# A change to a kernel

A Trainium2 kernel in raw Bass. Each change is traced through the code before it is run; then its result is given, and at the end why.

## The inputs

From the reference program:

~~~python
kernel_name = 'mk_seq_postln_d1_jaxref_r4_309a5f'
~~~

The reference program's inputs, by name, type and shape:

~~~text
L0_attn_x: float32 [8, 512, 256]
L0_attn_in_proj_w: float32 [512, 256]
L0_attn_in_proj_b: float32 [512]
L0_attn_conv_w: float32 [256, 1, 4]
L0_attn_conv_b: float32 [256]
L0_attn_bc_w: float32 [32, 256]
L0_attn_bc_b: float32 [32]
L0_attn_dt_w: float32 [256, 256]
L0_attn_dt_b: float32 [256]
L0_attn_A_log: float32 [256, 16]
L0_attn_D: float32 [256]
L0_attn_out_w: float32 [256, 256]
L0_attn_out_b: float32 [256]
L0_attn_ln_g: float32 [256]
L0_attn_ln_b: float32 [256]
L0_ffn_router_weight: float32 [8, 256]
L0_ffn_router_bias: float32 [8]
L0_ffn_gate_up_proj: float32 [8, 1024, 256]
L0_ffn_gate_up_proj_bias: float32 [8, 1024]
L0_ffn_down_proj: float32 [8, 256, 512]
L0_ffn_down_proj_bias: float32 [8, 256]
~~~

## The kernel

This version passes the check below. Parts that the changes do not touch are left out, as marked.

~~~python
from contextlib import ExitStack
import numpy as np
import concourse.bass as bass
from concourse import mybir
F32 = mybir.dt.float32
F32R = mybir.dt.float32r
BF16 = mybir.dt.bfloat16
U32 = mybir.dt.uint32
I32 = mybir.dt.int32
ALU = mybir.AluOpType
ACT = mybir.ActivationFunctionType
AX = mybir.AxisListType
P = 128
SEQS, LEN, D = 8, 512, 256
TOKENS = SEQS * LEN
STATE, TAPS = 16, 4
HALVES = D // P
CHPG = P // STATE
GROUPS = D // CHPG
QUADS = GROUPS // 4
SLOTS = GROUPS // 2
TT = LEN // P
EPS = 1e-5
E, TOPK, INNER = 8, 4, 512
ALPHA, LIMIT = 1.702, 7.0
TILE = 512
SUBS = TILE // P
# ... lines 28 to 31 left out
KD = D // P
W_GU, W_D, W_B = KD * 2 * INNER, CH * D, 2 * CH + D
W_ALL = W_GU + W_D + W_B
class Seq:
    def __init__(self, half, off):
        self.off, self.half = off, half
        self.n = 2 * half + off
        self.p = off % 2
        self.use = half + off // 2
    def at(self, d):
        return Seq(self.half, self.off + d)
class Round:
    FIRST, LAST = -1, SEQS + 1
    LOOP = range(3, SEQS - 1)
    def __init__(self, seq, like):
        self.s, self.like = seq, like
        self.a = like + 1 < SEQS
        self.b = 0 <= like < SEQS
        self.c = 0 <= like - 1 < SEQS
        self.d = 0 <= like - 2 < SEQS
        self.next_b = 0 <= like + 1 < SEQS
        self.e = 0 <= like - 3 < SEQS - 1
        self.last = like == Round.LAST
    def blocks(self):
        d, a, c = self.d, self.a, self.c
        return (["tr0", "tr1", "rt"] * d + ["in0", "in1", "cv0"] * a + ["cnt"] * d + ["cv1"] * a + ["o0", "o1"] * c
                + ["dt0", "dt1", "bb", "cc", "in2", "in3"] * a)
    def block(self, name):
        before = sum(len(Round(Seq(0, i), i).blocks()) for i in range(Round.FIRST, self.like))
        k = before + self.blocks().index(name)
        per = len(self.blocks()) // 2
        return k % 2, k // 2 + 1 + (0 if isinstance(self.s.half, int) else per * (self.s.n - self.like))
def rounds(eng):
    lo, hi = Round.LOOP.start, Round.LOOP.stop
    for i in range(Round.FIRST, lo):
        yield Round(Seq(0, i), i)
    with eng.Fori(lo // 2, hi // 2) as half:
        for off in range(2):
            yield Round(Seq(half, lo % 2 + off), lo + off)
    for i in range(hi, Round.LAST + 1):
        yield Round(Seq(0, i), i)
def constants():
# ... lines 74 to 81 stand in the diff
    e = np.arange(E)
    c["lower"] = np.broadcast_to(e[None, :] < e[:, None], (P, E, E))
    c["upper"] = np.broadcast_to(e[None, :] > e[:, None], (P, E, E))
    c["slot"] = np.broadcast_to(np.arange(TOPK)[:, None], (P, TOPK, E))
    c["queue"] = np.broadcast_to(e * QUEUE, (P, E))
    c["token"] = p[:, None] + P * np.arange(TT)[None, :]
# ... lines 88 to 91 left out
PLANNED = TILES + 2
CONSTANTS = constants()
class Steps:
    def __init__(self, eng, sem, use, per):
        self.eng, self.sem, self.base, self.per, self.k = eng, sem, use * per, per, 0
    def then(self, ins):
        self.k += 1
        ins.then_inc(self.sem, 1)
        self.eng.wait_ge(self.sem, self.base + self.k)
    def step(self, ins):
        self.k += 1
        k = self.k
        ins.then_inc(self.sem, 1)
        yield
        self.eng.wait_ge(self.sem, self.base + k)
def weave(*chains):
    chains = list(chains)
    while chains:
        for c in list(chains):
            if next(c, "end") == "end":
# ... lines 112 to 119 stand in the diff
        build(nc, ctx, ins, out)
def build(nc, ctx, ins, out):
    def sem(name):
        return ctx.enter_context(nc.semaphore(name))
    def sb(name, *shape, dt=F32, at=ctx):
        return at.enter_context(nc.sbuf_tensor(name, [P, *shape], dt))
    def part(tensor, at, *shape):
        n = int(np.prod(shape))
        letters = "abc"[:len(shape)]
        text = f"p ({' '.join(letters)}) -> p {' '.join(letters)}"
        return tensor[:, at:at + n].rearrange(text, **dict(zip(letters, shape)))
    def ps(name, cols, at=ctx):
# ... lines 132 to 137 stand in the diff
    out_rows = out.rearrange("s (t p) d -> s p t d", p=P)
    base = sb("base", E)
# ... lines 140 to 149 stand in the diff
    row_i = sb("row_i", PLANNED, dt=I32)
    base_i = sb("base_i", E, dt=I32)
    pairs_i = sb("pairs_i", 1, dt=I32)
    first_raw = sb("first_raw", W_ALL)
    first_wh = sb("first_wh", NWE, dt=F32R)
    first_wl = sb("first_wl", NWE, dt=F32R)
# ... lines 156 to 195 stand in the diff
    neg_mean = sb("neg_mean", 2, TT, at=one)
    rstd = sb("rstd", 2, TT, at=one)
    rows = [sb("rows0", TT, ROW, at=one), first_rows]
    x1t = sb("x1t", KD, LEN, at=one)
# ... lines 200 to 208 left out
    spot = sb("spot", TT, TOPK, E, at=one)
    spot_sum = sb("spot_sum", TT, TOPK, at=one)
# ... lines 211 to 229 stand in the diff
    s_left = sem("s_left")
    s_scat = [sem(f"s_scat{i}") for i in range(2)]
# ... lines 232 to 243 stand in the diff
            eng.wait_ge(s, n)
# ... lines 245 to 250 stand in the diff
        bank, n = r.block(name)
        eng.wait_ge(bank_full[bank], n)
        return p_bank[bank], bank_read[bank]
    c_tile, past = part(flat(expo[:, :, :]), 0, PLANNED, E), part(flat(expo[:, :, :]), PLANNED * E, 2, PLANNED, E)
# ... lines 255 to 260 left out
    s_rows = [sem(f"s_rows{i}") for i in range(2)]
    s_tr, s_tok, s_share = sem("s_tr"), sem("s_tok"), sem("s_share")
    s_ends = sem("s_ends")
    s_tload, s_plan, s_tables, s_pad = sem("s_tload"), sem("s_plan"), sem("s_tables"), sem("s_pad")
    s_w = [sem(f"s_w{i}") for i in range(2)]
    s_wh, s_wl, s_bias = sem("s_wh"), sem("s_wl"), sem("s_bias")
# ... lines 267 to 271 left out
    def plan(dve):
# ... lines 273 to 283 left out
        for i, edge in enumerate((upto, first)):
            last = dve.tensor_tensor(past[:, i, :, :], edge[:, :].unsqueeze(1).broadcast_to([P, PLANNED, E]),
# ... lines 286 to 310 left out
        at = slice(part * GU // 2, (part + 1) * GU // 2) if part < 2 else slice(GU, NWE)
# ... lines 312 to 314 left out
        at = slice(0, GU) if part == 0 else slice(GU, NWE)
# ... lines 316 to 330 left out
    def write_spare_rows(sp):
        sp.dma_start(queues[E * QUEUE:, :].rearrange("(p a) c -> p a c", a=SUBS), pad[:, :, :]).then_inc(s_pad, 16)
        sp.dma_start(total[TOKENS:, :].rearrange("(p a) d -> p a d", a=SUBS), pad[:, :, 0:D]).then_inc(s_pad, 16)
    def write_ends(sp, some):
        for e in some:
            row = sp.value_load(base_i[0:1, e:e + 1], min_val=e * QUEUE, max_val=e * QUEUE + TOKENS)
# ... lines 337 to 363 stand in the diff
                src, n = r.block(f"in{h}")
                pe.wait_ge(bank_read[src], n)
            b, _ = r.block(f"cv{h}")
            for j in some:
                mm = pe.matmul(p_bank[b][:, :], taps[:, TAPS * h + j, :], xpad[:, h, j:j + LEN],
# ... lines 369 to 397 stand in the diff
            if j == 0:
                after(pe, s_skip, 2 * s.n + half - 1)
            for c in range(4):
                mm = pe.matmul(p_y[half][32 * c:32 * c + 32, :], gather[:, j, :], read[quad % 2][:, c, :],
                               start=(j == 0), stop=(j == 3))
            mm.then_inc(s_quad, 1)
        def project_out(r, b):
# ... lines 405 to 419 stand in the diff
            s = r.s.at(-2)
            pe.wait_ge(s_x1, s.n + 1)
            for t in range(TT):
                mm = pe.transpose(bank[:, t * P:(t + 1) * P], rows[s.p][:, t, k * P:(k + 1) * P], ident[:, :])
            mm.then_inc(done, 1)
        def route(r):
            bank, done = block(r, "rt")
            for k in range(KD):
                src, n = r.block(f"tr{k}")
                pe.wait_ge(bank_read[src], n)
            for t in range(TT):
                for k in range(KD):
                    mm = pe.matmul(bank[:, t * E:(t + 1) * E], x1t[:, k, t * P:(t + 1) * P], wr[:, k, :],
                                   start=(k == 0), stop=(k == KD - 1))
            mm.then_inc(done, 1)
        def count(r):
            bank, done = block(r, "cnt")
# ... lines 437 to 439 left out
            for t in range(TT):
                n = TT - t
                mm = pe.matmul(bank[:, (t + 1) * E:(TT + 1) * E], ones[:, :],
                               chosen[:, t:t + 1, :].broadcast_to([P, n, E]), start=False, stop=(t == TT - 1),
                               skip_group_check=True)
# ... lines 445 to 454 stand in the diff
                    sum_states(r.s, t // 2 - 2)
                if r.d and t == 0:
# ... lines 457 to 467 left out
                if r.a and t in (4, 5):
                    half = TAPS // 2 * (t - 4)
                    convolve(r, 1, range(half, half + TAPS // 2))
                if r.c and t in (6, 7):
# ... lines 472 to 492 stand in the diff
            if m == 2:
                after(act, s_y, s.n - 1)
            to = xpad[:, m, TAPS - 1:TAPS - 1 + LEN] if m < 2 else sg[s.p][:, m - 2, :]
            act.activation(to, bank[:, :], ACT.Identity, bias=b_in[:, m:m + 1]).then_inc(done, 1)
        def store_conv(r, h):
            s = r.s.at(1)
            bank, done = full(act, r, f"cv{h}")
            after(act, s_skip, 2 * (s.n - 1))
            act.activation(xc[s.p][:, h, :], bank[:, :], ACT.Identity, bias=b_conv[:, h:h + 1]).then_inc(done, 1)
        def silu(r):
            s = r.s.at(1)
            for name in ("cv0", "cv1"):
                bank, n = r.block(name)
                act.wait_ge(bank_read[bank], n)
            act.activation(flat(xc[s.p][:, :, :]), flat(xc[s.p][:, :, :]), ACT.Silu).then_inc(s_silu, 1)
        def silu_gate(r):
            s = r.s.at(1)
            for name in ("in2", "in3"):
# ... lines 511 to 524 stand in the diff
            s = r.s.at(1)
            bank, n = r.block("dt1")
            act.wait_ge(bank_read[bank], n)
            act.activation(flat(expo[:, :, :]), flat(expo[:, :, :]), ACT.Exp, scale=-1.0).then_inc(s_exp, 1)
            act.wait_ge(s_exp, s.n + 1)
            if r.d:
                full(act, r, "rt")
            act.activation(flat(logp[:, :, :]), flat(expo[:, :, :]), ACT.Ln, bias=1.0).then_inc(s_log, 1)
# ... lines 533 to 562 stand in the diff
            act.dma_start(x[:, :, :], ins["x"][bass.ds(s.n, 1), :, :].rearrange("s (t p) d -> (s p) t d", p=P))\
               .then_inc(s_x, 16)
        def start_total(r):
            s = r.s.at(-1)
            act.wait_ge(s_x1, s.n + 1)
            act.dma_start(total_rows[bass.ds(s.n, 1), :, :, :].rearrange("s p t d -> (s p) t d"),
                          rows[s.p][:, :, 0:D]).then_inc(s_total[s.p], 16)
        def apply_norm(s, which, to, done):
            act.wait_ge(s_rstd, 4 * s.n + 2 * which + 2)
            for t in range(TT):
                last = act.activation(to[:, t, 0:D], z[:, t, :], ACT.Identity, bias=neg_mean[:, which, t:t + 1],
                                      scale=rstd[:, which, t:t + 1])
            last.then_inc(done, 1)
# ... lines 576 to 579 left out
        def store_x1t(r, k):
            bank, done = full(act, r, f"tr{k}")
            act.wait_ge(s_sum, SEQS if not r.a else r.s.n + 1)
            act.activation(x1t[:, k, :], bank[:, :], ACT.Copy).then_inc(done, 1)
        def router_exp(r):
            s = r.s.at(-2)
            act.wait_ge(s_rexp, 2 * s.n + 1)
# ... lines 587 to 608 stand in the diff
                    decays(r.s, t + 1)
                if r.like == Round.FIRST and t == SLOTS - 1:
                    act.wait_ge(s_set_dve, SET_DVE)
                if r.next_b and t == SLOTS - 1:
# ... lines 613 to 630 left out
                    load_x(r)
                if r.c and t == 14:
# ... lines 633 to 690 stand in the diff
            dve.tensor_scalar(flat(rest[:, :, :]), flat(expo[:, :, :]), 1.0, -1.0, ALU.add, ALU.add).then_inc(s_rest0, 1)
            dve.wait_ge(s_log, s.n + 1)
            dve.tensor_tensor(flat(relu[:, :, :]), flat(relu[:, :, :]), flat(logp[:, :, :]), ALU.add).then_inc(s_sum, 1)
            dve.wait_ge(s_rest0, s.n + 1)
            dve.tensor_tensor(flat(rest[:, :, :]), flat(expo[:, :, :]), flat(rest[:, :, :]), ALU.subtract)\
               .then_inc(s_rest, 1)
        def scan_inputs(r):
            s = r.s.at(1)
            dve.wait_ge(s_sum, s.n + 1)
# ... lines 700 to 729 stand in the diff
               .then_inc(s_skip, 1)
# ... lines 731 to 742 stand in the diff
            if b == 0:
                dve.wait_ge(s_x, 16 * (s.n + 1))
            dve.tensor_tensor(flat(z[:, 2 * b:2 * b + 2, :]), bank[:, :], flat(x[:, 2 * b:2 * b + 2, :]), ALU.add)\
               .then_inc(done, 1)
        def statistics(s, which):
            for t in range(TT):
                last = dve.bn_stats(stats[:, which, t, :], z[:, t, :])
            last.then_inc(s_stats, 1)
        def moments(s, which):
            steps = Steps(dve, s_norm, 2 * s.n + which, NORM_STEPS)
            dve.wait_ge(s_stats, 2 * s.n + which + 1)
            dve.memset(scrap[:, 0:1], 0.0)
            for t in range(TT):
                last = dve.bn_aggr(mv[:, which, t, :], stats[:, which, t, :])
            yield from steps.step(last)
            dve.tensor_scalar(mv[:, which, :, 1], mv[:, which, :, 1], EPS, None, ALU.add)
            yield from steps.step(dve.tensor_scalar(neg_mean[:, which, :], mv[:, which, :, 0], -1.0, None, ALU.mult))
            assert steps.k == steps.per, steps.k
# ... lines 761 to 772 left out
        def rank_experts(r, steps):
            s = r.s.at(-2)
            bank, done = full(dve, r, "rt")
            dve.tensor_tensor(lg[:, :, :], bank[:, 0:TT * E].rearrange("p (t e) -> p t e", e=E),
                              b_router[:, :].unsqueeze(1).broadcast_to([P, TT, E]), ALU.add).then_inc(done, 1)
            b, n = r.block("rt")
            dve.wait_ge(bank_read[b], n)
            other = lg[:, :, :].unsqueeze(2).broadcast_to([P, TT, E, E])
            own = lg[:, :, :].unsqueeze(3).broadcast_to([P, TT, E, E])
            dve.tensor_tensor(cmp[:, 0, :, :, :], other, own, ALU.is_ge)
            yield from steps.step(dve.tensor_tensor(cmp[:, 1, :, :, :], other, own, ALU.is_gt))
            dve.tensor_tensor(cmp[:, 0, :, :, :], cmp[:, 0, :, :, :], lower[:, :, :].unsqueeze(1).broadcast_to([P, TT, E, E]), ALU.mult)
            yield from steps.step(dve.tensor_tensor(cmp[:, 1, :, :, :], cmp[:, 1, :, :, :], upper[:, :, :].unsqueeze(1).broadcast_to([P, TT, E, E]), ALU.mult))
            yield from steps.step(dve.tensor_tensor(cmp[:, 0, :, :, :], cmp[:, 0, :, :, :], cmp[:, 1, :, :, :], ALU.add))
            dve.tensor_reduce(top[:, :], lg[:, :, :], AX.X, ALU.max)
            yield from steps.step(dve.tensor_reduce(rank[:, :, :], cmp[:, 0, :, :, :], AX.X, ALU.add))
            dve.tensor_scalar(chosen[:, 0:TT, :], rank[:, :, :], float(TOPK), None, ALU.is_lt).then_inc(s_chosen, 1)
            dve.tensor_tensor(ex[:, :, :], lg[:, :, :], top[:, :].unsqueeze(2).broadcast_to([P, TT, E]), ALU.subtract)\
               .then_inc(s_rexp, 1)
# ... lines 792 to 802 left out
        def take_counts(r, steps):
            bank, done = full(dve, r, "cnt")
            steps.then(dve.tensor_tensor(place[:, :, :], bank[:, 0:TT * E].rearrange("p (t e) -> p t e", e=E),
                                         base[:, :].unsqueeze(1).broadcast_to([P, TT, E]), ALU.add))
            dve.tensor_tensor(base[:, :], base[:, :], bank[:, TT * E:(TT + 1) * E], ALU.add).then_inc(done, 1)
        def places(r, steps):
            s = r.s.at(-2)
            yield from steps.step(dve.tensor_tensor(spot[:, :, :, :], rank[:, :, :].unsqueeze(2).broadcast_to([P, TT, TOPK, E]),
                                         slot[:, :, :].unsqueeze(1).broadcast_to([P, TT, TOPK, E]), ALU.is_equal))
# ... lines 812 to 845 stand in the diff
                    b, n = r.block("cnt")
                    dve.wait_ge(bank_read[b], n)
                    dve.tensor_copy(base_i[:, :], base[:, :]).then_inc(s_ends, 1)
                if r.d and t == 5:
# ... lines 850 to 857 stand in the diff
                    first_statistics(r)
                    weave(moments(r.s.at(-1), 0))
# ... lines 860 to 862 left out
                    skip_path(r.s, 0)
                if r.a and t == 11:
# ... lines 865 to 874 stand in the diff
            quad, _, _, tiles = pair_of(t)
            n = SLOTS * s.n + t
            pool.wait_ge(s_state, n + 1)
            after(pool, s_quad, QUADS * s.n + quad - 1)
            pool.tensor_tensor(read[quad % 2][:, tiles[0]:tiles[0] + 2, :], state[t % 4][:, :, :],
                               c_rep[s.p][:, :].unsqueeze(1).broadcast_to([P, 2, LEN]), ALU.mult).then_inc(s_read, 1)
        def power(s, which):
            pool.wait_ge(s_norm, NORM_STEPS * (2 * s.n + which + 1))
            pool.tensor_tensor(rstd[:, which, :], mv[:, which, :, 1], neg_half[:, :], ALU.pow).then_inc(s_rstd, 1)
            pool.wait_ge(s_rstd, 4 * s.n + 2 * which + 1)
            pool.tensor_tensor(neg_mean[:, which, :], neg_mean[:, which, :], rstd[:, which, :], ALU.mult)\
                .then_inc(s_rstd, 1)
        def scale(r):
# ... lines 888 to 910 left out
        for r in rounds(pool):
            for t in range(SLOTS):
# ... lines 913 to 927 left out
                if r.c and t == 10:
                    scale(r)
                if r.c and t == 13:
                    power(r.s.at(-1), 1)
# ... lines 932 to 948 stand in the diff
            pe_stage1(pe)
        @block.scalar
        def _(act):
# ... lines 952 to 955 left out
        def _(dve):
            dve_stage1(dve)
            plan(dve)
        @block.gpsimd
        def _(pool):
            pool_stage1(pool)
            rest_of_weights(pool, Seq(0, 0), 0)
# ... lines 963 to 969 stand in the diff
            sp.wait_ge(s_ends, 3)
            write_ends(sp, range(E // 2))
            sp.wait_ge(s_tables, 1)
            load_weights(sp, Seq(0, 0))
            write_ends(sp, range(E // 2, E))
            for i in range(2):
                sp.wait_ge(s_total[i], 16 * (SEQS // 2))
                sp.wait_ge(s_scat[i], 16 * TT * TOPK * (SEQS // 2))
# ... lines 978 to 983 left out
    raw_w.append(sb("raw_w1", W_ALL, at=two))
# ... lines 985 to 1013 left out
    def tiles(eng, last_p):
# ... lines 1015 to 1019 left out
    def pe_stage2(pe):
        last_p = last_pair(pe)
        def transpose_tile(t):
            pe.wait_ge(s_rows[t.p], 16 * (t.use + 1))
            after(pe, s_xl, KD * t.n)
            for k in range(KD):
                for a in range(SUBS):
                    mm = pe.transpose(p_x[k][:, a * P:(a + 1) * P], xq[t.p][:, a, k * P:(k + 1) * P], ident[:, :])
                mm.then_inc(s_tr, 1)
        def up_projection(t, i):
# ... lines 1030 to 1034 left out
            for to, at in ((p_g[i % 2], i * P), (p_up[i % 2], INNER + i * P)):
                for k in range(KD):
                    c = k * 2 * INNER + at
                    for m, (w, v) in enumerate(((wh, xh), (wh, xl), (wl, xh))):
                        mm = pe.matmul(to[:, :], w[t.p][:, c:c + P], v[t.p][:, k, :],
                                       start=(k == 0 and m == 0), stop=(k == KD - 1 and m == 2))
            mm.then_inc(s_gu, 1)
        def down_projection(t, i):
# ... lines 1043 to 1049 left out
            for a in range(SUBS):
                to = p_o[a // 2][:, (a % 2) * D:(a % 2 + 1) * D]
                for m, (v, w) in enumerate(((ah, wh), (ah, wl), (al, wh))):
                    mm = pe.matmul(to, v[:, i, a * P:(a + 1) * P], w[t.p][:, c:c + D],
# ... lines 1054 to 1069 left out
    def act_stage2(act):
# ... lines 1071 to 1090 left out
        def weigh_output(t):
            act.wait_ge(s_share, t.n + 1)
            for a in range(SUBS):
                if a % 2 == 0:
                    act.wait_ge(s_o, 2 * t.n + a // 2 + 1)
                last = act.activation(o_v[t.p][:, a, :], o_v[t.p][:, a, :], ACT.Copy, scale=share[t.p][:, a:a + 1])
# ... lines 1097 to 1249 left out
        sem(n) for n in ("s_stats3", "s_mv3", "s_eps3", "s_pow3", "s_rstd3", "s_normed", "s_store"))
# ... lines 1251 to 1302 left out
    small = {
        **CONSTANTS,
        "wr": np.ascontiguousarray(i["ffn_router_weight"].T.reshape(KD, P, E).transpose(1, 0, 2)),
        "rate": np.ascontiguousarray(i["A_log"].reshape(GROUPS, P).T),
        "b_in": cols(i["in_proj_b"]),
        "b_conv": cols(i["conv_b"]),
        "b_dt": cols(i["dt_b"]),
        "skip": cols(i["D"]),
        "b_bc": np.ascontiguousarray(np.tile(i["bc_b"].reshape(2, STATE), (1, CHPG)).T),
# ... lines 1312 to 1331 left out
    ins = {k: nc.dram_tensor(f"in_{k}", a.shape, mybir.dt.from_np(a.dtype), kind="ExternalInput").ap()
           for k, a in arrays.items()}
# ... lines 1334 to 1337 left out
~~~

## The check

Each version is built for the chip and then run in the instruction-level simulator with its race detector on. The run must end, and the outputs must be finite and agree with the reference within bounds. A version can fail by a data race, a semaphore race, a deadlock, NaN or inf, wrong values, a read of memory that it has not written, or a refusal by the build. The simulator fills memory that was never written with NaN and refuses most reads of bytes that still belong to an earlier tile.

## Change 1, to the kernel above

~~~diff
--- before.py
+++ after.py
@@ -74,8 +74,8 @@
     p = np.arange(P)
     col = np.arange(P)
     c = {}
-    c["pick"] = (p[:, None, None] % 64 == CHPG * np.arange(8)[None, :, None] + col[None, None, :] // STATE)
-    c["gather"] = np.arange(32)[None, None, :] == CHPG * np.arange(4)[None, :, None] + p[:, None, None] // STATE
+    c["pick"] = (p[:, None] % STATE == col[None, :] // CHPG) & (p[:, None] // STATE == col[None, :] % CHPG)
+    c["gather"] = np.arange(32)[None, None, :] == CHPG * np.arange(4)[None, :, None] + p[:, None, None] % CHPG
     c["ident"] = p[:, None] == col[None, :]
     c["before"] = p[:, None] < col[None, :]
     c["ones"] = np.ones((P, P))
@@ -112,8 +112,8 @@
                 chains.remove(c)
 NW = 2 * D + D + D + 2 * STATE
 SMALL = (("wr", KD, E), ("gather", 4, 32), ("ident", P), ("lower", E, E), ("upper", E, E), ("slot", TOPK, E),
-         ("queue", E), ("spill", SUBS), ("token", TT), ("rate", GROUPS), ("b_in", 4), ("b_conv", HALVES),
-         ("b_dt", HALVES), ("skip", HALVES), ("b_bc", 2), ("taps", HALVES, TAPS), ("ln_g", D), ("ln_b", D),
+         ("queue", E), ("spill", SUBS), ("token", TT), ("rate", GROUPS), ("b_bc", 2), ("b_in", 4), ("b_conv", HALVES),
+         ("b_dt", HALVES), ("skip", HALVES), ("taps", HALVES, TAPS), ("ln_g", D), ("ln_b", D),
          ("b_router", E))
 def program(nc, ins, out):
     with ExitStack() as ctx:
@@ -132,6 +132,7 @@
         return at.enter_context(nc.psum_tensor(name, [P, cols], F32))
     queues = nc.dram_tensor("queues", [E * QUEUE + TILE, ROW], F32).ap()
     total = nc.dram_tensor("total", [TOKENS + TILE, D], F32).ap()
+    scan_in = nc.dram_tensor("scan_in", [2, 2, D, LEN], F32).ap()
     GU = KD * 2 * INNER
     NWE = GU + CH * D
     total_rows = total[0:TOKENS, :].rearrange("(s t p) d -> s p t d", t=TT, p=P)
@@ -140,10 +141,12 @@
     small = sb("small", sum(int(np.prod(shape)) for _, *shape in SMALL))
     at, small_parts = 0, {}
     for name, *shape in SMALL:
+        if name == "rate":
+            raw_scan = small[:, at:at + GROUPS + 2]
         small_parts[name] = part(small, at, *shape)
         at += int(np.prod(shape))
-    (wr, gather, ident, lower, upper, slot, c_queue, c_spill, token, rate, b_in, b_conv, b_dt, skip, b_bc, tap, ln_g,
-     ln_b, b_router) = small_parts.values()
+    (wr, gather, ident, lower, upper, slot, c_queue, c_spill, token, raw_rate, raw_b_bc, b_in, b_conv, b_dt, skip, tap,
+     ln_g, ln_b, b_router) = small_parts.values()
     scrap = sb("scrap", 3)
     neg_half = sb("neg_half", TT)
     expert_i = sb("expert_i", PLANNED, dt=I32)
@@ -156,40 +159,33 @@
     first_rows = sb("first_rows", SUBS, ROW)
     one = ctx.enter_context(ExitStack())
     IN, DT_, OUT, BC = 0, 2 * D, 3 * D, 4 * D
-    w_hi = sb("w_hi", KD, NW, dt=F32R, at=one)
-    w_lo = sb("w_lo", KD, NW, dt=F32R, at=one)
-    bc_hi = sb("bc_hi", KD, 2, P, dt=F32R, at=one)
-    bc_lo = sb("bc_lo", KD, 2, P, dt=F32R, at=one)
-    pick = sb("pick", 8, P, dt=F32R, at=one)
+    w = sb("w", KD, NW, at=one)
+    bc_w = sb("bc_w", KD, 2, P, at=one)
     taps = sb("taps", HALVES * TAPS, P, at=one)
-    bo_hi = sb("bo_hi", D, dt=F32R, at=one)
-    bo_lo = sb("bo_lo", D, dt=F32R, at=one)
-    ones_r = sb("ones_r", P, dt=F32R, at=one)
+    set_up = sb("set_up", 2 * P + D, at=one)
+    c_before, ones_f, b_out = set_up[:, 0:P], set_up[:, P:2 * P], set_up[0:1, 2 * P:2 * P + D]
+    reorder = sb("reorder", P, at=one)
+    rate = sb("scan_rate", GROUPS, at=one)
+    b_bc = sb("scan_b_bc", 2, at=one)
     before = sb("before", P, dt=BF16, at=one)
     ones = sb("ones", P, dt=BF16, at=one)
     A = KD * LEN
     xt = part(first_raw, 0, KD, LEN)
-    xt_hi = part(first_wh, 0, KD, LEN)
-    xt_lo = part(first_wh, A, KD, LEN)
     x = sb("x", TT, D, at=one)
     xpad = part(first_raw, 2 * A, HALVES, TAPS - 1 + LEN)
     xc = [sb(f"xc{i}", HALVES, LEN, at=one) for i in range(2)]
     sg = [sb(f"sg{i}", HALVES, LEN, at=one) for i in range(2)]
-    xc_hi = part(first_wh, 2 * A, KD, LEN)
-    xc_lo = part(first_wl, 0, KD, LEN)
     relu = part(first_raw, A, HALVES, LEN)
     expo = sb("expo", HALVES, LEN, at=one)
     rest = sb("rest", HALVES, LEN, at=one)
-    dt_st = [part(first_wl, A, 2 * HALVES, LEN), sb("dt_st1", 2 * HALVES, LEN, dt=F32R, at=one)]
-    u_st = [sb(f"u_st{i}", 2 * HALVES, LEN, dt=F32R, at=one) for i in range(2)]
-    b_rep = [sb(f"b_rep{i}", LEN, at=one) for i in range(2)]
+    RING = 4
+    u_rep = [part(first_wh, A * i, 2, LEN).bitcast(F32) for i in range(RING - 1)] + [sb("u_rep", 2, LEN, at=one)]
+    dt_rep = [part(first_wl, A * i, 2, LEN).bitcast(F32) for i in range(RING - 1)] + [sb("dt_rep", 2, LEN, at=one)]
     c_rep = [sb(f"c_rep{i}", LEN, at=one) for i in range(2)]
     decay = [sb(f"decay{i}", 2, LEN, at=one) for i in range(2)]
     state = [sb(f"state{i}", 2, LEN, at=one) for i in range(4)]
     read = [sb(f"read{i}", 4, LEN, at=one) for i in range(2)]
     y = sb("y", HALVES, LEN, at=one)
-    y_hi = sb("y_hi", HALVES, LEN, dt=F32R, at=one)
-    y_lo = sb("y_lo", HALVES, LEN, dt=F32R, at=one)
     z = sb("z", TT, D, at=one)
     stats = sb("stats", 2, TT, 6, at=one)
     mv = sb("mv", 2, TT, 2, at=one)
@@ -211,19 +207,22 @@
     index = [sb(f"index{i}", TT * TOPK, dt=U32, at=one) for i in range(2)]
     pone = ctx.enter_context(ExitStack())
     p_bank = [ps(f"p_bank{i}", 512, at=pone) for i in range(2)]
-    p_dt = [ps(f"p_dt{i}", LEN, at=pone) for i in range(2)]
-    p_u = ps("p_u", 2 * LEN, at=pone)
+    p_b = [ps(f"p_b{i}", LEN, at=pone) for i in range(2)]
+    p_bu = ps("p_bu", 2 * LEN, at=pone)
     p_y = [ps(f"p_y{i}", LEN, at=pone) for i in range(2)]
     s_const, s_raw = sem("s_const"), sem("s_raw")
     s_set_dve, s_set_act, s_set_pool = sem("s_set_dve"), sem("s_set_act"), sem("s_set_pool")
     s_xt, s_x = sem("s_xt"), sem("s_x")
     bank_full = [sem(f"bank_full{i}") for i in range(2)]
     bank_read = [sem(f"bank_read{i}") for i in range(2)]
-    s_xt_hi, s_xt_lo, s_silu, s_xc_hi, s_xc_lo = (sem(n) for n in ("s_xt_hi", "s_xt_lo", "s_silu", "s_xc_hi", "s_xc_lo"))
-    s_exp, s_log, s_rest0, s_rest, s_sum, s_dt, s_u = (sem(n) for n in ("s_exp", "s_log", "s_rest0", "s_rest", "s_sum", "s_dt", "s_u"))
-    s_hi, s_lo = sem("s_hi"), sem("s_lo")
-    s_pdt, s_pu, s_decay, s_bu, s_state, s_read, s_quad = (sem(n) for n in ("s_pdt", "s_pu", "s_decay", "s_bu", "s_state", "s_read", "s_quad"))
-    s_skip, s_y, s_y_hi, s_y_lo = (sem(n) for n in ("s_skip", "s_y", "s_y_hi", "s_y_lo"))
+    s_silu, s_exp, s_log, s_rest0, s_rest, s_sum, s_dt, s_u = (
+        sem(n) for n in ("s_silu", "s_exp", "s_log", "s_rest0", "s_rest", "s_sum", "s_dt", "s_u"))
+    s_put = [sem(f"s_put{i}") for i in range(2)]
+    s_urep = [sem(f"s_urep{i}") for i in range(RING)]
+    s_dtrep = [sem(f"s_dtrep{i}") for i in range(RING)]
+    s_order, s_decay, s_bu, s_state, s_read, s_quad = (
+        sem(n) for n in ("s_order", "s_decay", "s_bu", "s_state", "s_read", "s_quad"))
+    s_skip, s_y = sem("s_skip"), sem("s_y")
     s_norm, s_rstd, s_normed1, s_scaled, s_x1 = (sem(n) for n in ("s_norm", "s_rstd", "s_normed1", "s_scaled", "s_x1"))
     s_route, s_rexp, s_chosen, s_index = (sem(n) for n in ("s_route", "s_rexp", "s_chosen", "s_index"))
     s_scrap = sem("s_scrap")
@@ -232,12 +231,8 @@
     s_total = [sem(f"s_total{i}") for i in range(2)]
     s_stats, s_residual = sem("s_stats"), sem("s_residual")
     NORM_STEPS, ROUTE_STEPS = 2, 13
-    raw = read[0][:, :, :].rearrange("p a b -> p (a b)")
-    raw_w0, raw_w1 = raw[:, 0:NW], read[1][:, :, :].rearrange("p a b -> p (a b)")[:, 0:NW]
-    raw_pick = decay[0][:, :, :].rearrange("p a b -> p (a b)")
-    c_before, c_ones, b_out = state[0][:, 0, 0:P], state[0][:, 0, P:2 * P], state[0][0:1, 0, 2 * P:2 * P + D]
-    loads = [(raw_w0, ins["weights"][0]), (small[:, :], ins["small"]), (raw_w1, ins["weights"][1]),
-             (state[0][:, 0, :], ins["set_up"]), (raw_pick, ins["pick"])]
+    loads = [(w[:, 0, :], ins["weights"][0]), (small[:, :], ins["small"]), (w[:, 1, :], ins["weights"][1]),
+             (set_up[:, :], ins["set_up"]), (reorder[:, :], ins["pick"])]
     SETUP = 16 * len(loads)
     def after(eng, s, n):
         if not isinstance(n, int) or n > 0:
@@ -245,6 +240,8 @@
     def pair_of(t):
         quad = t // 2
         return quad, quad // 4, quad % 4, (2 * (t % 2), 2 * (t % 2) + 1)
+    def arrived(eng, sems, s, t):
+        eng.wait_ge(sems[t % RING], 32 * (SLOTS // RING * s.n + t // RING + 1))
     def flat(ap):
         return ap.rearrange("p a b -> p (a b)")
     def full(eng, r, name):
@@ -337,27 +334,23 @@
             sp.dma_start(queues[bass.ds(row, TILE), :].rearrange("(p a) c -> p a c", a=SUBS), pad[:, :, :]).then_inc(s_pad, 16)
     def pe_stage1(pe):
         pe.wait_ge(s_const, SETUP)
-        pe.wait_ge(s_set_dve, 2)
+        pe.matmul(p_y[0][:, 0:GROUPS + 2], reorder[:, :], raw_scan, start=True, stop=True).then_inc(s_order, 1)
+        pe.wait_ge(s_set_dve, 1)
         def block(r, name):
             bank, n = r.block(name)
             after(pe, bank_read[bank], n - 1)
             return p_bank[bank], bank_full[bank]
-        def product(out, hi, lo, rhs_hi, rhs_lo, stop=True):
+        def product(out, weight, rhs, stop=True):
             for k in range(KD):
-                for n, (a, b) in enumerate(((hi, rhs_hi), (hi, rhs_lo), (lo, rhs_hi))):
-                    mm = pe.matmul(out, a(k), b(k), start=(k == 0 and n == 0),
-                                   stop=(k == KD - 1 and n == 2 and stop))
+                mm = pe.matmul(out, weight(k), rhs(k), start=(k == 0), stop=(k == KD - 1 and stop))
             return mm
-        def weight(at, n, part):
-            return lambda k: part[:, k, at:at + n]
+        def columns(at, n):
+            return lambda k: w[:, k, at:at + n]
         def project(r, m):
             bank, done = block(r, f"in{m}")
             if m == 0:
-                pe.wait_ge(s_xt_hi, r.s.at(1).n + 1)
-                pe.wait_ge(s_xt_lo, r.s.at(1).n + 1)
-            at = IN + m * P
-            product(bank[:, :], weight(at, P, w_hi), weight(at, P, w_lo),
-                    lambda k: xt_hi[:, k, :], lambda k: xt_lo[:, k, :]).then_inc(done, 1)
+                pe.wait_ge(s_xt, 16 * (r.s.at(1).n + 1))
+            product(bank[:, :], columns(IN + m * P, P), lambda k: xt[:, k, :]).then_inc(done, 1)
         def convolve(r, h, some):
             if 0 in some:
                 bank, _ = block(r, f"cv{h}")
@@ -369,29 +362,11 @@
                                start=(j == 0), stop=(j == TAPS - 1))
             if TAPS - 1 in some:
                 mm.then_inc(bank_full[b], 1)
-        def from_xc(r, name, hi, lo):
+        def from_xc(r, name, weight):
             bank, done = block(r, name)
             if name == "dt0":
-                pe.wait_ge(s_xc_hi, r.s.at(1).n + 1)
-                pe.wait_ge(s_xc_lo, r.s.at(1).n + 1)
-            product(bank[:, :], hi, lo, lambda k: xc_hi[:, k, :], lambda k: xc_lo[:, k, :]).then_inc(done, 1)
-        def replicate(s, t):
-            quad, half, j, tiles = pair_of(t)
-            if t == 0:
-                pe.wait_ge(s_hi, 2 * s.n + 2)
-                pe.wait_ge(s_lo, s.n + 1)
-            q = 2 * half + t % 2
-            for i, c in enumerate(tiles):
-                which = j + 4 * (c % 2)
-                if i == 0:
-                    after(pe, s_bu, SLOTS * s.n + t)
-                mm = pe.matmul(p_u[:, i * LEN:(i + 1) * LEN], pick[:, which, :], u_st[s.p][:, q, :],
-                               start=True, stop=True)
-            mm.then_inc(s_pu, 1)
-            for i, c in enumerate(tiles):
-                which = j + 4 * (c % 2)
-                after(pe, s_decay, GROUPS * s.n + 2 * t + i - 1)
-                pe.matmul(p_dt[i][:, :], pick[:, which, :], dt_st[s.p][:, q, :], start=True, stop=True).then_inc(s_pdt, 1)
+                pe.wait_ge(s_silu, 2 * r.s.at(1).n + 1)
+            product(bank[:, :], weight, lambda k: xc[r.s.at(1).p][:, k, :]).then_inc(done, 1)
         def sum_states(s, quad):
             half, j = quad // 4, quad % 4
             pe.wait_ge(s_read, SLOTS * s.n + 2 * quad + 2)
@@ -405,15 +380,12 @@
             bank, done = block(r, f"o{b}")
             s = r.s.at(-1)
             if b == 0:
-                pe.wait_ge(s_y_hi, s.n + 1)
-                pe.wait_ge(s_y_lo, s.n + 1)
+                pe.wait_ge(s_y, s.n + 1)
             for i in range(2):
                 to = bank[:, i * D:(i + 1) * D]
                 at = (2 * b + i) * P
-                product(to, lambda k: y_hi[:, k, at:at + P], lambda k: y_lo[:, k, at:at + P],
-                        lambda k: w_hi[:, k, OUT:OUT + D], lambda k: w_lo[:, k, OUT:OUT + D], stop=False)
-                pe.matmul(to, ones_r[0:1, :], bo_hi[0:1, :], start=False, stop=False)
-                mm = pe.matmul(to, ones_r[0:1, :], bo_lo[0:1, :], start=False, stop=True)
+                product(to, lambda k: y[:, k, at:at + P], columns(OUT, D), stop=False)
+                mm = pe.matmul(to, ones_f[0:1, :], b_out, start=False, stop=True)
             mm.then_inc(done, 1)
         def transpose_rows(r, k):
             bank, done = block(r, f"tr{k}")
@@ -445,10 +417,6 @@
             mm.then_inc(done, 1)
         for r in rounds(pe):
             for t in range(SLOTS):
-                if r.b and t < SLOTS - 1:
-                    replicate(r.s, t + 1)
-                if r.next_b and t == SLOTS - 1:
-                    replicate(r.s.at(1), 0)
                 if t in (0, 2) and r.c:
                     sum_states(r.s.at(-1), QUADS - 2 + t // 2)
                 if t >= 4 and t % 2 == 0 and r.b:
@@ -472,21 +440,19 @@
                     project_out(r, t - 6)
                 if r.a and t == 8:
                     for i in range(HALVES):
-                        at = DT_ + i * P
-                        from_xc(r, f"dt{i}", weight(at, P, w_hi), weight(at, P, w_lo))
+                        from_xc(r, f"dt{i}", columns(DT_ + i * P, P))
                 if r.like == Round.FIRST and t == 9:
                     pe.wait_ge(s_set_dve, SET_DVE)
                 if r.a and t == 9:
                     for i in range(2):
-                        from_xc(r, ("bb", "cc")[i], lambda k: bc_hi[:, k, i, :], lambda k: bc_lo[:, k, i, :])
+                        from_xc(r, ("bb", "cc")[i], lambda k: bc_w[:, k, i, :])
                 if r.a and t in (10, 11):
                     project(r, t - 8)
     def act_stage1(act):
         act.wait_ge(s_const, SETUP)
-        act.activation(rate[:, :], rate[:, :], ACT.Exp).then_inc(s_set_act, 1)
-        def split_x(s):
-            act.wait_ge(s_xt, 16 * (s.n + 1))
-            act.activation(flat(xt_hi[:, :, :]), flat(xt[:, :, :]), ACT.Copy).then_inc(s_xt_hi, 1)
+        act.wait_ge(s_order, 1)
+        act.activation(rate[:, :], p_y[0][:, 0:GROUPS], ACT.Exp).then_inc(s_set_act, 1)
+        act.activation(b_bc[:, :], p_y[0][:, GROUPS:GROUPS + 2], ACT.Copy).then_inc(s_set_act, 1)
         def store_in(r, m):
             s = r.s.at(1)
             bank, done = full(act, r, f"in{m}")
@@ -511,14 +477,10 @@
                 bank, n = r.block(name)
                 act.wait_ge(bank_read[bank], n)
             act.activation(flat(sg[s.p][:, :, :]), flat(sg[s.p][:, :, :]), ACT.Silu).then_inc(s_silu, 1)
-        def split_xc(r):
-            s = r.s.at(1)
-            act.wait_ge(s_silu, 2 * s.n + 1)
-            act.activation(flat(xc_hi[:, :, :]), flat(xc[s.p][:, :, :]), ACT.Copy).then_inc(s_xc_hi, 1)
         def store_dt(r, h):
             bank, done = full(act, r, f"dt{h}")
-            if h == 0:
-                after(act, s_lo, r.s.at(1).n)
+            if h == 0 and r.b:
+                act.wait_ge(s_put[r.s.p], 32 * (r.s.use + 1))
             act.activation(relu[:, h, :], bank[:, :], ACT.Relu, bias=b_dt[:, h:h + 1])
             act.activation(expo[:, h, :], bank[:, :], ACT.Abs, bias=b_dt[:, h:h + 1]).then_inc(done, 1)
         def softplus(r):
@@ -533,30 +495,19 @@
         def store_bc(r, i):
             s = r.s.at(1)
             bank, done = full(act, r, ("bb", "cc")[i])
-            after(act, s_read, SLOTS * (s.n - 1))
-            to = (b_rep, c_rep)[i][s.p]
+            after(act, (s_bu, s_read)[i], SLOTS * (s.n - 1))
+            if r.like == Round.FIRST:
+                act.wait_ge(s_set_act, 2)
+            to = (p_b, c_rep)[i][s.p]
             act.activation(to[:, :], bank[:, :], ACT.Identity, bias=b_bc[:, i:i + 1]).then_inc(done, 1)
-        def split_scan_inputs(r):
-            s = r.s.at(1)
-            act.wait_ge(s_dt, s.n + 1)
-            act.wait_ge(s_u, s.n + 1)
-            after(act, s_pu, SLOTS * (s.n - 1))
-            for st, src in ((dt_st, expo), (u_st, relu)):
-                act.activation(st[s.p][0:64, 0::2, :], src[0:64, :, :], ACT.Copy)
-                act.activation(st[s.p][64:128, 1::2, :], src[64:128, :, :], ACT.Copy).then_inc(s_hi, 1)
         def decays(s, t):
             quad, half, j, tiles = pair_of(t)
             after(act, s_state, SLOTS * s.n + t - 1)
+            arrived(act, s_dtrep, s, t)
             for i, c in enumerate(tiles):
-                act.wait_ge(s_pdt, GROUPS * s.n + 2 * t + i + 1)
                 g = 16 * half + j + 4 * c
-                act.activation(decay[t % 2][:, i, 1:LEN], p_dt[i][:, 1:LEN], ACT.Exp, scale=rate[:, g:g + 1])\
+                act.activation(decay[t % 2][:, i, 1:LEN], dt_rep[t % RING][:, i, 1:LEN], ACT.Exp, scale=rate[:, g:g + 1])\
                    .then_inc(s_decay, 1)
-        def split_y(r):
-            s = r.s.at(-1)
-            act.wait_ge(s_y, s.n + 1)
-            after(act, s_x1, s.n)
-            act.activation(flat(y_hi[:, :, :]), flat(y[:, :, :]), ACT.Copy).then_inc(s_y_hi, 1)
         def load_x(r):
             s = r.s
             after(act, s_residual, s.n - 1)
@@ -587,22 +538,15 @@
             act.activation(flat(ex[:, :, :]), flat(ex[:, :, :]), ACT.Exp).then_inc(s_rexp, 1)
         for r in rounds(act):
             for t in range(SLOTS):
-                if r.a and t == 0:
-                    split_x(r.s.at(1))
                 if r.d and t == 3:
                     router_exp(r)
-                if r.c and t == 4:
-                    split_y(r)
                 if r.a and t == 6:
                     store_conv(r, 1)
                     silu(r)
-                    split_xc(r)
                 if r.a and t == 9:
                     softplus(r)
                 if r.a and t in (11, 12):
                     store_in(r, t - 9)
-                if r.a and t == 12:
-                    split_scan_inputs(r)
                 if r.a and t == 14:
                     silu_gate(r)
                 if r.b and t < SLOTS - 1:
@@ -633,58 +577,35 @@
                     second_norm(r)
                 if r.c and t == 15:
                     start_total(r)
-    SET_DVE = 4
+    SET_DVE = 3
     def dve_setup(dve):
         dve.wait_ge(s_const, SETUP)
-        dve.tensor_copy(w_hi[:, 0, :], raw_w0)
-        dve.tensor_copy(w_hi[:, 1, :], raw_w1).then_inc(s_set_dve, 1)
         for i in range(HALVES * TAPS):
             dve.tensor_scalar(taps[:, i, :], ident[:, :], tap[:, i // TAPS, i % TAPS:i % TAPS + 1], None, ALU.mult)
         for h in range(2):
-            dve.memset(xpad[:, h, 0:TAPS - 1], 0.0)
-        dve.wait_ge(s_set_dve, 1)
-        dve.tensor_tensor(w_lo[:, 0, :], raw_w0, w_hi[:, 0, :].bitcast(F32), ALU.subtract)
-        dve.tensor_tensor(w_lo[:, 1, :], raw_w1, w_hi[:, 1, :].bitcast(F32), ALU.subtract).then_inc(s_set_dve, 1)
+            last = dve.memset(xpad[:, h, 0:TAPS - 1], 0.0)
+        last.then_inc(s_set_dve, 1)
     def dve_setup_rest(dve):
-        dve.wait_ge(s_set_dve, 2)
         dve.memset(neg_half[:, :], -0.5)
         dve.tensor_copy(base[:, :], c_queue[:, :])
-        dve.tensor_copy(bo_hi[0:1, :], b_out)
-        dve.tensor_copy(ones_r[:, :], c_ones)
-        dve.tensor_copy(flat(pick[:, :, :]), raw_pick)
         dve.tensor_copy(before[:, :], c_before)
-        dve.tensor_copy(ones[:, :], c_ones)
+        dve.tensor_copy(ones[:, :], ones_f)
         dve.memset(scrap[:, 2:3], 0.0).then_inc(s_left, 1)
         dve.memset(chosen[:, :, :], 0.0)
         for k in range(KD):
-            for half, to in ((w_hi, bc_hi), (w_lo, bc_lo)):
-                for i in range(2):
-                    src = half[:, k, BC + STATE * i:BC + STATE * (i + 1)].bitcast(F32)
-                    dve.tensor_copy(to[:, k, i, :].rearrange("p (r n) -> p r n", n=STATE),
-                                    src.unsqueeze(1).broadcast_to([P, CHPG, STATE]))
+            for i in range(2):
+                src = w[:, k, BC + STATE * i:BC + STATE * (i + 1)]
+                dve.tensor_copy(bc_w[:, k, i, :].rearrange("p (n r) -> p n r", r=CHPG),
+                                src.unsqueeze(2).broadcast_to([P, STATE, CHPG]))
         for h in range(2):
             last = dve.memset(rows[h][:, :, :], 0.0)
         last.then_inc(s_set_dve, 1)
-        dve.wait_ge(s_set_dve, 3)
-        dve.tensor_tensor(bo_lo[0:1, :], b_out, bo_hi[0:1, :].bitcast(F32), ALU.subtract)
         for h in range(2):
             dve.memset(decay[h][:, :, 0:1], 0.0)
         dve.wait_ge(s_set_act, 1)
         dve.tensor_scalar(rate[:, :], rate[:, :], -1.0, None, ALU.mult).then_inc(s_set_dve, 1)
     def dve_stage1(dve):
         dve_setup(dve)
-        def f32(ap):
-            return ap.bitcast(F32)
-        def split_x(s):
-            dve.wait_ge(s_xt_hi, s.n + 1)
-            after(dve, s_xc_hi, s.n)
-            dve.tensor_tensor(flat(xt_lo[:, :, :]), flat(xt[:, :, :]), f32(flat(xt_hi[:, :, :])), ALU.subtract)\
-               .then_inc(s_xt_lo, 1)
-        def split_xc(r):
-            s = r.s.at(1)
-            dve.wait_ge(s_xc_hi, s.n + 1)
-            dve.tensor_tensor(flat(xc_lo[:, :, :]), flat(xc[s.p][:, :, :]), f32(flat(xc_hi[:, :, :])), ALU.subtract)\
-               .then_inc(s_xc_lo, 1)
         def softplus_rest(r):
             s = r.s.at(1)
             dve.wait_ge(s_exp, s.n + 1)
@@ -700,30 +621,25 @@
             dve.wait_ge(s_rest, s.n + 1)
             dve.tensor_tensor(flat(expo[:, :, :]), flat(relu[:, :, :]), flat(rest[:, :, :]), ALU.add).then_inc(s_dt, 1)
             dve.wait_ge(s_dt, s.n + 1)
+            dve.wait_ge(s_silu, 2 * s.n + 1)
             dve.tensor_tensor(flat(relu[:, :, :]), flat(expo[:, :, :]), flat(xc[s.p][:, :, :]), ALU.mult).then_inc(s_u, 1)
-        def split_scan_inputs(r, which):
-            s = r.s.at(1)
-            dve.wait_ge(s_hi, 2 * s.n + which + 1)
-            st, src = ((dt_st, expo), (u_st, relu))[which]
-            dve.tensor_tensor(st[s.p][64:128, 0::2, :], src[0:64, :, :], f32(st[s.p][0:64, 0::2, :]), ALU.subtract)
-            last = dve.tensor_tensor(st[s.p][0:64, 1::2, :], src[64:128, :, :], f32(st[s.p][64:128, 1::2, :]),
-                                     ALU.subtract)
-            if which == 1:
-                last.then_inc(s_lo, 1)
         def weigh_inputs(r, t):
             s = r.s
             if t == 0:
-                dve.wait_ge(s_hi, 2 * s.n + 2)
-            dve.wait_ge(s_pu, SLOTS * s.n + t + 1)
-            after(dve, s_read, SLOTS * s.n + t - 3)
-            u = p_u[:, :].rearrange("p (a b) -> p a b", a=2)
-            dve.tensor_tensor(state[t % 4][:, :, :], u, b_rep[s.p][:, :].unsqueeze(1).broadcast_to([P, 2, LEN]), ALU.mult).then_inc(s_bu, 1)
+                before_this = Round(s.at(-1), r.like - 1)
+                bank, n = before_this.block("bb")
+                dve.wait_ge(bank_read[bank], n)
+            arrived(dve, s_urep, s, t)
+            after(dve, s_state, SLOTS * s.n + t)
+            dve.tensor_tensor(p_bu[:, :].rearrange("p (a b) -> p a b", a=2), u_rep[t % RING][:, :, :],
+                              p_b[s.p][:, :].unsqueeze(1).broadcast_to([P, 2, LEN]), ALU.mult).then_inc(s_bu, 1)
         def scan(s, t):
             n = SLOTS * s.n + t
             dve.wait_ge(s_bu, n + 1)
             dve.wait_ge(s_decay, 2 * n + 2)
-            dve.tensor_tensor_scan(flat(state[t % 4][:, :, :]), flat(decay[t % 2][:, :, :]),
-                                   flat(state[t % 4][:, :, :]), 0.0, ALU.mult, ALU.add).then_inc(s_state, 1)
+            after(dve, s_read, n - 3)
+            dve.tensor_tensor_scan(flat(state[t % 4][:, :, :]), flat(decay[t % 2][:, :, :]), p_bu[:, :],
+                                   0.0, ALU.mult, ALU.add).then_inc(s_state, 1)
         def skip_path(s, h):
             dve.wait_ge(s_quad, QUADS * s.n + 4 * h + 4)
             dve.scalar_tensor_tensor(y[:, h, :], xc[s.p][:, h, :], skip[:, h:h + 1], p_y[h][:, :], ALU.mult, ALU.add)\
@@ -731,12 +647,8 @@
         def gate(r):
             s = r.s.at(-1)
             dve.wait_ge(s_skip, 2 * s.n + 2)
+            dve.wait_ge(s_silu, 2 * s.n + 2)
             dve.tensor_tensor(flat(y[:, :, :]), flat(y[:, :, :]), flat(sg[s.p][:, :, :]), ALU.mult).then_inc(s_y, 1)
-        def split_y(r):
-            s = r.s.at(-1)
-            dve.wait_ge(s_y_hi, s.n + 1)
-            dve.tensor_tensor(flat(y_lo[:, :, :]), flat(y[:, :, :]), f32(flat(y_hi[:, :, :])), ALU.subtract)\
-               .then_inc(s_y_lo, 1)
         def add_input(r, b):
             s = r.s.at(-1)
             bank, done = full(dve, r, f"o{b}")
@@ -812,34 +724,22 @@
             yield from steps.step(dve.tensor_tensor(spot[:, :, :, :], spot[:, :, :, :],
                                          place[:, :, :].unsqueeze(2).broadcast_to([P, TT, TOPK, E]), ALU.mult))
             yield from steps.step(dve.tensor_reduce(spot_sum[:, :, :], spot[:, :, :, :], AX.X, ALU.add))
-        def scan_slot(r, t):
-            if r.b:
-                weigh_inputs(r, t)
-                yield
-            if t == 0 and r.c:
-                scan(r.s.at(-1), SLOTS - 1)
-            if t > 0 and r.b:
-                scan(r.s, t - 1)
         for r in rounds(dve):
             for t in range(SLOTS):
                 if r.like == Round.FIRST and t == 2:
                     dve_setup_rest(dve)
+                if r.b:
+                    weigh_inputs(r, t)
                 if r.d and t == 2:
                     route_steps = Steps(dve, s_route, r.s.at(-2).n, ROUTE_STEPS)
-                    weave(scan_slot(r, t), rank_experts(r, route_steps))
-                elif r.c and t == 13:
-                    weave(scan_slot(r, t), moments(r.s.at(-1), 1))
-                else:
-                    weave(scan_slot(r, t))
-                if r.a and t == 1:
-                    split_x(r.s.at(1))
+                    weave(rank_experts(r, route_steps))
+                if r.c and t == 13:
+                    weave(moments(r.s.at(-1), 1))
                 if r.c and t == 3:
                     skip_path(r.s.at(-1), 1)
                     gate(r)
                 if r.d and t == 4:
                     take_counts(r, route_steps)
-                if r.c and t == 5:
-                    split_y(r)
                 if r.last and t == 0:
                     make_padding(dve)
                 if r.last and t == 4:
@@ -850,8 +750,6 @@
                     weave(weigh_experts(r, route_steps), places(r, route_steps))
                     assert route_steps.k == ROUTE_STEPS
                     dve.tensor_copy(index[r.s.at(-2).p][:, :], flat(spot_sum[:, :, :])).then_inc(s_index, 1)
-                if r.a and t == 7:
-                    split_xc(r)
                 if r.c and t in (7, 8):
                     add_input(r, t - 7)
                 if r.c and t == 8:
@@ -865,10 +763,8 @@
                     scan_inputs(r)
                 if r.c and t == 12:
                     residual(r)
-                if r.a and t == 13:
-                    split_scan_inputs(r, 0)
-                if r.a and t == 14:
-                    split_scan_inputs(r, 1)
+                if r.b:
+                    scan(r.s, t)
     def pool_stage1(pool):
         pool.wait_ge(s_set_dve, SET_DVE)
         def read_state(s, t):
@@ -932,17 +828,45 @@
             if r.last:
                 scatter(r.s.at(-2), range(9, TT * TOPK))
     def sp_stage1(sp):
-        def load_sequence(s):
-            after(sp, s_xt_lo, s.n)
+        def load_sequence(r):
+            s = r.s.at(1)
+            if r.like > Round.FIRST:
+                bank, n = Round(r.s.at(-1), r.like - 1).block("in3")
+                sp.wait_ge(bank_full[bank], n)
             sp.dma_start(xt[:, :, :], ins["x_t"][bass.ds(s.n, 1), :, :].rearrange("s (k p) l -> (s p) k l", p=P))\
               .then_inc(s_xt, 16)
-        load_sequence(Seq(0, 0))
-        for to, src in loads:
-            sp.dma_start(to, src).then_inc(s_const, 16)
-        load_sequence(Seq(0, 1))
-        with sp.Fori(1, SEQS // 2) as half:
-            for s in range(2):
-                load_sequence(Seq(half, s))
+        def put(s):
+            after(sp, s_bu, SLOTS * (s.n - 1))
+            after(sp, s_decay, GROUPS * (s.n - 1))
+            for which, tile, done in ((1, expo, s_dt), (0, relu, s_u)):
+                sp.wait_ge(done, s.n + 1)
+                sp.dma_start(scan_in[s.p, which, :, :].rearrange("(h p) l -> p h l", p=P), tile[:, :, :])\
+                  .then_inc(s_put[s.p], 16)
+        def replicate(s, t):
+            _, half, j, _ = pair_of(t)
+            if t == 0:
+                sp.wait_ge(s_put[s.p], 32 * (s.use + 1))
+            n = SLOTS * s.n + t - RING + 1
+            after(sp, s_decay, 2 * n)
+            after(sp, s_bu, n)
+            for which, tile, done in ((1, dt_rep, s_dtrep), (0, u_rep, s_urep)):
+                for i in range(2):
+                    at = half * P + (t % 2) * 64 + i * 32 + j * CHPG
+                    rows_of = scan_in[s.p, which, at:at + CHPG, :]
+                    sp.dma_start(tile[t % RING][:, i, :], rows_of.unsqueeze(0).broadcast_to([STATE, CHPG, LEN]))\
+                      .then_inc(done[t % RING], 16)
+        for i in range(Round.FIRST, SEQS):
+            r = Round(Seq(0, i), i)
+            if r.a:
+                load_sequence(r)
+            if r.like == Round.FIRST:
+                for to, src in loads:
+                    sp.dma_start(to, src).then_inc(s_const, 16)
+            for t in range(SLOTS):
+                if r.b:
+                    replicate(r.s, t)
+            if r.a:
+                put(r.s.at(1))
     with nc.Block() as block:
         @block.tensor
         def _(pe):
@@ -963,7 +887,7 @@
         @block.sync
         def _(sp):
             sp_stage1(sp)
-            sp.wait_ge(s_lo, SEQS)
+            sp.wait_ge(s_put[1], 32 * (SEQS // 2))
             sp.dma_start(c_tile.rearrange("p a b -> p (a b)"), ins["tile"]).then_inc(s_tload, 16)
             sp.wait_ge(s_ends, 2)
             write_spare_rows(sp)
~~~

### Trace

1. The diff in order.
 - `pick` becomes a 128x128 permutation; `gather` becomes state-major.
 - `SMALL` puts `b_bc` beside `rate`; `raw_scan` spans both.
 - DRAM `scan_in` is new. The hi/lo splits go; `w`, `bc_w`, `set_up`, `reorder`, `scan_rate`, `scan_b_bc` come. Rings `u_rep`, `dt_rep` (three in `first_wh`/`first_wl`, one fresh each).
 - PSUM: `p_b` x2 and `p_bu` replace `p_dt`, `p_u`.
 - Semaphores `s_put`, `s_urep`, `s_dtrep`, `s_order`; `arrived`.
 - PE: fp32 products, no `replicate`. ACT: splits gone, B goes to PSUM, decays read `dt_rep`. DVE: setup, `weigh_inputs`, `scan` moved. SP: unrolled rounds with `load_sequence`, `put`, `replicate`; new tail wait.

2. Layout. `A_log.reshape(GROUPS, P).T` puts row p = channel*16+state. `pick` gives column n*8+ch a one at p%16=n, p//16=ch, so the product has row n*8+ch. `bc_w` is written "(n r)" with r=8, same order; the broadcast source [16, 8, 512] fills partition n*8+ch; `gather` uses p % 8. All agree. Channel start: `half*P + (t%2)*64 + i*32 + j*CHPG`; for t=5, quad 2, half 0, j=2, tiles (2,3): 80 and 112, equal to 32c+8j. The rate column 16*half+j+4c is the same group. Values fit.

3. Space. PSUM: 2 `p_bank`, 2 `p_b`, 2 for `p_bu` (1024 fp32), 2 `p_y`: 8 banks. `first_wh` has NWE = 2048+4*256 = 3072 columns; three rings of 1024 fill it exactly. SBUF shrinks: `u_st` and `dt_st1` alone return 24 KiB, the two new rings cost 8 KiB. Closed.

4. Setup. Can ACT read `p_y[0]` before PE writes? PE waits SETUP, multiplies, increments `s_order`; ACT waits for it. `rate` is negated after `s_set_act` 1, giving `s_set_dve` its third count, and SET_DVE is 3. Counts: `last.then_inc` after taps and xpad (1), rows memset (2), rate (3). PE waits 1 for taps, SET_DVE before `bc_w`. `b_bc` is waited for by `s_set_act` 2 in the first `store_bc`. `sum_states` overwrites `p_y[0]` only after `s_read`, which descends from ACT's later decays. Ordered.

5. Operands. `weigh_inputs` reads SBUF `u_rep` and PSUM `p_b`, writes PSUM fp32; `scan` reads SBUF decay and PSUM `p_bu`. The Trainium skill permits one PSUM tensor input per VectorE instruction and asks 4-byte writes; both hold. The K=1 bias matmul takes both operands from partition 0. DMAs cast nothing: `bitcast(F32)`.

6. `p_b`. Does DVE read B before it is stored? At t=0 it waits `bank_read` of "bb" in the preceding round; in the loop body like=3 uses like 2, whose block list is 16 long too, so 8 counts per bank per round carries over. Overwrite: `after(act, s_bu, SLOTS*(n-1))`, meaning sequence n-2 was fully weighed. While ACT writes one `p_b`, DVE reads the other bank, so no collision.

7. `p_bu` and `state`. weigh for slot N waits `s_state` N; scan waits `s_bu` N+1, `s_decay` 2N+2 and `s_read` N-3, so `state[t%4]`'s previous tenant N-4 was read. DVE's own read-after-write has a semaphore, as the Trainium skill requires.

8. Ring. Slot N lands on ring N%4, two DMAs of 16. SP first waits `s_decay` 2(N-3), `s_bu` N-3, so slot N-4 was consumed, and its consumers had waited the full 32. Sequence 0, t=0: need 32. t=4: n=1, waits 2 and 1, target 64. Sequence 3, t=15: 32*(12+3+1)=512. Only one use is in flight per semaphore, so partial counts of a later use cannot satisfy an earlier wait.

9. `scan_in`, `expo`, `relu`. put(n) waits `s_bu` 16(n-1), `s_decay` 32(n-1): all replicates of n-2 have landed. replicate t=0 waits `s_put[p]` 32*(use+1). `store_dt` for sequence i+1 waits sequence i's put, so the DMA sources are not overwritten early. Tail: `s_put[1]` 128 is sequence 7, so `c_tile` may overwrite `expo`.

10. `xt`. Reload waits `bank_full` of the previous round's "in3", the last projection to read it; PE waits `s_xt`. Closed.

11. `y`. PE now reads it directly. DVE's next write is `skip_path(r.s, 0)` after `add_input` at t 7 and 8, which waits for o0 and o1 full, hence PE has read it. `dt0` waits `s_silu` 2n+1; `scan_inputs` and `gate` gained `s_silu` waits in place of the removed ones. `xc` reuse still goes through `s_skip`.

12. Deadlock? SP round i: load, replicate 0..15, put(i+1). Replicate 15 needs slot 11's bu and decays. put needs `s_u`, produced at DVE t=11 after weigh(11) only. ACT's decays(i+1, 0) at t=15 waits replicate(i+1, 0), behind put(i+1) and the load, which needs "in3" (PE t=11, ACT stores "in2" and "in3" at 11 and 12, before 15). ACT decays(t+1) needs `s_state` through slot t-1 only, ahead of DVE's scan(t). skip_path 0 near t=10 needs quad 3, that is slots 6 and 7. No cycle.

13. Reuse after stage 1. ACT's conversions into `first_wh` come after weight loads that follow `s_ends` 3 from DVE's last round; Pool's, into `first_wl`, follow its own last `read_state`, downstream of every scan. Some of those lines are left out.

14. Left out: how `small` and `pick` are packed on the host. Whether `dma_start` takes [128, 512] against [16, 8, 512] is not shown; element counts match. The Trainium skill's partition rule concerns the SBUF side, whose dim 0 is a plain 128.

15. No fault emerges. The riskiest new access is the DMA refill of `u_rep`/`dt_rep`; `after(sp, s_decay, 2 * n)` and `after(sp, s_bu, n)` close it. The remaining doubt is the DMA shape and host packing. The forecast is a pass.

Verdict before the run: it passes the check (chance of passing: 77 in 100).

### Result

The version passed the check. It also gave the right result on a Trainium2 chip.

## Why change 1 passed

A near version failed with a data race:

~~~text
RaceCondition: Single-core race (core 0)
WRITE(p_bu) without proper synchronization with prior op READ(p_bu) which is DVE instruction #32, but this WRITE is only synchronized with DVE instructions through #31.
Prior Instruction I-1904 : DVE TensorScalarPtr wait:S[s_decay]>=2 out=[dt.float32@state0_set:[[1024, 128], [1, 1024]]] in=[dt.float32@decay0_set:[[1024, 128], [1, 1024]], 0, dt.float32@p_bu_set:[[1024, 128], [1, 1024]]] op0=AluOpType.mult reverse0=False op1=AluOpType.add reverse1=False apply_transpose=False is_tensor_scalar_addr=False is_scalar_tensor_tensor=True is_tensor_tensor_scan=True negate_second_output=False  update:S[s_state]++1
[cut]
~~~

From that version to this one:

~~~diff
--- before.py
+++ after.py
@@ -631,4 +631,5 @@
                 dve.wait_ge(bank_read[bank], n)
             arrived(dve, s_urep, s, t)
+            after(dve, s_state, SLOTS * s.n + t)
             dve.tensor_tensor(p_bu[:, :].rearrange("p (a b) -> p a b", a=2), u_rep[t % RING][:, :, :],
                               p_b[s.p][:, :].unsqueeze(1).broadcast_to([P, 2, LEN]), ALU.mult).then_inc(s_bu, 1)
~~~

The near version broke at the single `p_bu`, which replaces per-slot products written straight into `state[t % 4]`. Every slot's `weigh_inputs` overwrites all of `p_bu`, and the preceding slot's `scan` reads all of it. Both run on DVE, and the Trainium skill says the drain between Vector instructions does not make a same-engine read-after-write safe without a semaphore; the checker asks for one on this write after read too.

The line that orders them is `after(dve, s_state, SLOTS * s.n + t)`. Slot N = SLOTS*s.n + t waits for `s_state` at N, and the scan of slot N-1 raises it to N. For slot 0 of the first sequence the bound is 0 and no wait is needed.

The near version lacks exactly this line. Its message names a WRITE of `p_bu` not synchronised with DVE instruction #32, a scan that waits `s_decay` >= 2, writes `state0` and raises `s_state`: the scan of slot 0. The writer is not printed; likely it is the slot 1 `tensor_tensor`. `arrived` waits for the DMAs and does not order DVE behind the preceding slot's scan, and the scan's `s_read` wait concerns `state`. In the old kernel the product went into `state[t % 4]`, so adjacent slots used different buffers.

The trace in hindsight. The forecast was right. Step 7 decided it: "weigh for slot N waits `s_state` N", the line whose removal gives the near version's race.

Two reasons are loose. Step 8 says "its consumers had waited the full 32"; 32 is what each use adds, while the waits are cumulative: 32 for the first use, 64 and upward later, as the same step's 512 shows. Step 13 rested on lines left out.

Recounted and sound: ring target 512 for sequence 3, t=15; `s_put[1]` 128; three `SET_DVE` counts; 3072 columns in `first_wh`, with `CH`, whose line is left out, taken as 4; eight PSUM banks.

The result settles step 14's doubts on host packing and the [128, 512] against [16, 8, 512] DMA, and step 13's reuse.

To carry over. When per-slot buffers are merged into one that successive slots overwrite, check that each write is ordered behind the previous slot's last reader, for instance by a semaphore wait that covers that reader or by an explicit drain, even when writer and reader are on the same Vector engine.
